# A change to a kernel

A Trainium2 kernel in raw Bass. Each change is traced through the code before it is run; then its result is given, and at the end why.

## The inputs

From the reference program:

~~~python
kernel_name = 'mk_adj_preln_d1_adj_r2_481446'
_drawn_inputs = setup_inputs
def setup_inputs(seed: int=0):
    np.random.seed(seed)
    _w = jnp.asarray
    def _rec_inputs():
        import jax
        import jax.numpy as jnp
        _gk = jax.random.key(seed)
        x = 7.22e-05 + 1 * jax.random.normal(jax.random.fold_in(_gk, 1), (64, 128, 1024), jnp.float32)
        _a = jax.random.bernoulli(jax.random.fold_in(_gk, 2), 0.125, (128, 128))
        _a = jnp.logical_or(_a, jnp.swapaxes(_a, -1, -2))
        _a = jnp.logical_or(_a, jnp.eye(128, dtype=bool))
        _af = _a.astype(jnp.float32)
        _af = _af * jax.random.uniform(jax.random.fold_in(_gk, 3), (128, 128), jnp.float32, 0.05, 0.27663)
        adj = _af
        return (x, adj)
    x, adj = _rec_inputs()
    def _L0_gnn_setup():
        import jax, jax.numpy as jnp
        import numpy as np
        N, B, T = (1024, 16, 128)
        key = jax.random.key(seed)
        k1, k2, k3, k4 = jax.random.split(key, 4)
        x = jax.random.normal(k1, (B, T, N), dtype=jnp.float32)
        weight = jax.random.normal(k2, (T, T), dtype=jnp.float32) * (1.0 / np.sqrt(T))
        bias = jax.random.normal(k3, (T,), dtype=jnp.float32) * 0.01
        u = jax.random.uniform(k4, (N * N, 2), dtype=jnp.float32, minval=1e-06, maxval=1.0 - 1e-06)
        gumbel = -jnp.log(-jnp.log(u))
        return {'x': x, 'weight': weight, 'bias': bias, 'gumbel': gumbel}
    _L0_gnn_all = _L0_gnn_setup()
    _L0_gnn_in = {k: v for k, v in _L0_gnn_all.items() if k in ('bias', 'gumbel')}
    del _L0_gnn_all
    return {'x': x, 'adj': adj, 'L0_gnn_bias': _L0_gnn_in['bias'], 'L0_gnn_gumbel': _L0_gnn_in['gumbel']}
def setup_inputs(seed=0):
    import zlib
    import numpy as np
    out = dict(_drawn_inputs(seed))
    spreads = {}
    factors = {'L0_gnn_bias': 8.0, 'L0_gnn_gumbel': 3.781}
    for name, (base, spread) in spreads.items():
        noise = np.random.default_rng([zlib.crc32(name.encode()), seed]).standard_normal(out[name].shape)
        drawn = base * np.exp(spread * noise) if base else spread * noise
        out[name] = jnp.asarray(drawn.astype(out[name].dtype))
    for name, factor in factors.items():
        out[name] = (out[name] * factor).astype(out[name].dtype)
    return out
~~~

## The kernel

This version passes the check below. Lines that stand in the diff are not repeated here, as marked.

~~~python
from contextlib import ExitStack
import concourse.bass as bass
from concourse import mybir
ALU = mybir.AluOpType
ACT = mybir.ActivationFunctionType
F32 = mybir.dt.float32
# ... lines 7 to 18 stand in the diff
    S = N // P
    H = N // 2
    G = 4
    RING = 4
    STEPS = B // G // RING
    CHUNKS_STEP = S // STEPS
    XB = 4
    assert T == P and B % (G * RING) == 0 and S % STEPS == 0 and CHUNKS_STEP == 2 and B % XB == 0
    x_btn = x.rearrange("b t n -> t b n")
    out_btn = out.rearrange("b t n -> t b n")
    gumbel_rows = gumbel.rearrange("(c p n) k -> p c n k", p=P, n=N)
    bias_col = bias.rearrange("(t a) -> t a", a=1)
    with ExitStack() as ctx:
        top = [16512]
        def place(offset, name, shape, dtype):
            return nc.alloc_sbuf_tensor_at(name, shape, dtype, offset=offset)
        def region(size):
            start = top[0]
            top[0] += size
            return start
        def keep(name, shape, dtype=F32):
            size = 1
            for s in shape[1:]:
                size *= s
            return place(region(-(-size * (2 if dtype in (BF16, F16) else 4) // 32) * 32), name, shape, dtype)
        def sem(name):
            return ctx.enter_context(nc.semaphore(name))
        ROW = 4 * N
# ... lines 47 to 69 stand in the diff
        col_a = keep("col_a", [P, S])
        col_b = keep("col_b", [P, S])
# ... lines 72 to 77 stand in the diff
        self_common = keep("self_common", [P, S])
        all_common = keep("all_common", [P, S])
        max_common = keep("max_common", [P, 1])
        inv_max = keep("inv_max", [P, 1])
        a = region(RING * G * ROW)
        x1 = place(a, "x1", [P, RING, G, N], F32)
        W_hi = place(a, "W_hi", [P, S, N], F32R)
        W_lo = place(a + S * ROW, "W_lo", [P, S, N], F32R)
        b_ = region(S * ROW)
        noise = place(b_, "noise", [P, S, N], F32)
        y = place(b_, "y", [P, N], F32)
# ... lines 89 to 109 stand in the diff
        ps = ctx.enter_context(nc.psum_tensor("ps", [P, 4, N], F32))
        SUM, COLS, ROWS, Y = 0, 1, 2, 3
        consts_ready = sem("consts_ready")
        consts_zero = sem("consts_zero")
# ... lines 114 to 131 stand in the diff
        sumsq_done = sem("sumsq_done")
        col_v_ready = sem("col_v_ready")
        col_sqrt_ready = sem("col_sqrt_ready")
        col_step = sem("col_step")
        diag_ready = sem("diag_ready")
        row_done = sem("row_done")
        feats_ready = sem("feats_ready")
# ... lines 139 to 154 stand in the diff
        x2_in = [sem(f"x2_in{k}") for k in range(XB)]
        h_ready = sem("h_ready")
        h_hi_ready = sem("h_hi_ready")
        h_lo_ready = sem("h_lo_ready")
        y_done = sem("y_done")
        y_ready = sem("y_ready")
        y_hi_ready = sem("y_hi_ready")
        y_lo_ready = sem("y_lo_ready")
        agg_done = sem("agg_done")
        scaled_ready = sem("scaled_ready")
        result_ready = sem("result_ready")
        result_stored = [sem(f"result_stored{k}") for k in range(2)]
        def rows(t):
            return t.rearrange("p (c n) -> p c n", n=P)
# ... lines 169 to 192 stand in the diff
                sp.wait_ge(result_ready, b + 1)
                sp.dma_start(out_btn[:, ds(b, 1), :], result[:, parity:parity + 1]).then_inc(result_stored[parity], 16)
            with sp.Fori(0, B // XB - 1) as i:
                b = i * XB
                for k in range(XB):
                    store(b + k, k % 2)
                    sp.dma_start(x2[:, k:k + 1], x_btn[:, ds(b + k + XB, 1), :]).then_inc(x2_in[k], 16)
            for k in range(XB):
                store(B - XB + k, k % 2)
            for k in range(2):
                sp.wait_ge(result_stored[k], 16 * (B // 2 + 1))
        @block.gpsimd
        def _(pool):
            pool.memset(ident[:], 0.0).then_inc(consts_zero, 1)
            pool.memset(ones[:], 1.0).then_inc(consts_ready, 1)
            pool.memset(zeros[:], 0.0).then_inc(consts_ready, 1)
            pool.wait_ge(consts_zero, 1)
            pool.affine_select(out=ident[:], in_=ident[:], compare_op=ALU.not_equal, fill=1.0, base=0,
# ... lines 211 to 242 stand in the diff
            with pool.Fori(0, B // XB - 1) as i:
                b = i * XB + 3
                for k in range(XB):
                    low_h(b + k + 1)
                    low_y(b + k, (3 + k) % 2)
# ... lines 248 to 287 stand in the diff
                act.copy(h_hi[:], h[:]).then_inc(h_hi_ready, 1)
            def high_y(b, parity):
                act.wait_ge(y_ready, b + 1)
# ... lines 291 to 304 stand in the diff
                    high_h(b, k, i)
                    high_y(b - 1, (k + 1) % 2)
            high_y(B - 1, (B - 1) % 2)
        @block.vector
        def _(dve):
            def refine(v, root, inv, tmp, out_, sem_, n0):
                dve.reciprocal(inv, root).then_inc(sem_, 1)
                dve.wait_ge(sem_, n0 + 1)
                dve.tensor_tensor(tmp[0], inv, inv, ALU.mult).then_inc(sem_, 1)
                dve.wait_ge(sem_, n0 + 2)
                dve.tensor_tensor(tmp[1], tmp[0], v, ALU.mult).then_inc(sem_, 1)
                dve.wait_ge(sem_, n0 + 3)
                dve.tensor_scalar(tmp[2], tmp[1], -0.5, 1.5, ALU.mult, ALU.add).then_inc(sem_, 1)
# ... lines 318 to 348 stand in the diff
            dve.wait_ge(avg_ready, 1)
            dve.tensor_tensor(feats[:], avg[:], ps[:, ROWS], ALU.mult).then_inc(feats_ready, 1)
            dve.wait_ge(noise_made, S)
            for s in range(S):
# ... lines 353 to 389 stand in the diff
                if not (isinstance(b, int) and b == 0):
                    dve.wait_ge(y_hi_ready, b)
                    dve.wait_ge(y_lo_ready, b)
# ... lines 393 to 399 stand in the diff
                                         in1=x2[:, slot], op0=ALU.add, op1=ALU.add).then_inc(result_ready, 1)
# ... lines 401 to 409 stand in the diff
                    b = i * XB + k
                    scale_y(b)
                    finish(b - 1, (k + 1) % 2, (k - 1) % XB, 16 * (i * 2 + (k - 1) // 2 + 1))
# ... lines 413 to 431 stand in the diff
                mm = pe.matmul(ps[:, COLS, s:s + 1], avg_sq[:, s * P:s * P + P], ones[:, 0:1], start=True, stop=True)
            mm.then_inc(sumsq_done, 1)
            def spread_diag(n):
                pe.wait_ge(diag_ready, n)
                for half in range(2):
                    mm = pe.matmul(ps[:, ROWS, half * H:half * H + H], ones[:],
                                   diag[:, half * (S // 2):(half + 1) * (S // 2), :], start=True, stop=True)
                mm.then_inc(row_done, 1)
            spread_diag(1)
            pe.wait_ge(feats_ready, 1)
            for s in range(S):
                if s >= 2:
                    pe.wait_ge(adj_ready, s - 1)
                for half in range(2):
                    mm = pe.matmul(ps[:, s % 2, half * H:half * H + H], feats[:, s * P:s * P + P],
                                   feats[:, half * H:half * H + H], start=True, stop=True)
                mm.then_inc(sim_done, 1)
# ... lines 449 to 472 stand in the diff
                                       nmask[:, c, half * H:half * H + H], start=(c == 0), stop=(c == S - 1))
                mm.then_inc(common_done, 1)
            def project(b):
                pe.wait_ge(h_hi_ready, b + 1)
                pe.wait_ge(h_lo_ready, b + 1)
                if not (isinstance(b, int) and b == 0):
                    pe.wait_ge(y_ready, b)
                for s in range(S):
                    node = slice(s * P, s * P + P)
                    pe.matmul(ps[:, Y, node], h_hi[:, node], w_hi[:], start=True, stop=False)
# ... lines 483 to 517 stand in the diff
                    project(b + k + 1)
                    aggregate(b + k, (1 + k) % 2)
            aggregate(B - 1, (B - 1) % 2)
_INS = ['x', 'adj', 'L0_gnn_bias', 'L0_gnn_gumbel']
_OUTS = [((64, 128, 1024), 'float32')]
def kernel(**inputs):
    import numpy as _np
    import concourse.bacc as _bacc
    from concourse import mybir as _mybir
    from concourse.bass_utils import run_bass_kernel_spmd as _run
    nc = _bacc.Bacc("TRN2", target_bir_lowering=False, num_devices=1)
    arrays, args = {}, []
    for name in _INS:
        a = _np.ascontiguousarray(inputs[name])
        arrays[f"in_{name}_dram"] = a
        args.append(nc.dram_tensor(f"in_{name}_dram", a.shape, _mybir.dt.from_np(a.dtype), kind="ExternalInput").ap())
    for i, (shape, dtype) in enumerate(_OUTS):
        dt = _mybir.dt.from_np(_np.dtype(dtype))
        args.append(nc.dram_tensor(f"out_{i}_dram", shape, dt, kind="ExternalOutput").ap())
    gnn_program(nc, *args)
    r = _run(nc, [arrays], core_ids=[0])
    got = tuple(r.results[0][f"out_{i}_dram"] for i in range(len(_OUTS)))
    return got[0]
~~~

## The check

Each version is built for the chip and then run in the instruction-level simulator with its race detector on. The run must end, and the outputs must be finite and agree with the reference within bounds. A version can fail by a data race, a semaphore race, a deadlock, NaN or inf, wrong values, a read of memory that it has not written, or a refusal by the build. The simulator fills memory that was never written with NaN and refuses most reads of bytes that still belong to an earlier tile.

## Change 1, to the kernel above

~~~diff
--- before.py
+++ after.py
@@ -7,12 +7,17 @@
 F32R = mybir.dt.float32r
 BF16 = mybir.dt.bfloat16
 F16 = mybir.dt.float16
+I32 = mybir.dt.int32
 AX_X = mybir.AxisListType.X
 RMAX = bass.bass_isa.ReduceOp.max
 ds = bass.ds
 EPS = 1e-5
 NORM_MIN = 1e-12
 DEG_MIN = 1e-6
+H_SCALE = 1024.0
+W_TOP = 2.0 ** 14
+W_MIN = 1e-30
+EXPONENT = 0x7F800000
 def gnn_program(nc, x, weight, bias, gumbel, out):
     B, T, N = x.shape
     P = 128
@@ -47,23 +52,30 @@
         ident = keep("ident", [P, P])
         ident_bf = keep("ident_bf", [P, P], BF16)
         ones = keep("ones", [P, P])
-        ones_r = keep("ones_r", [P, 2], F32R)
         zeros = keep("zeros", [P, H])
         w_in = keep("w_in", [P, P])
-        w_hi = keep("w_hi", [P, P], F32R)
-        w_lo = keep("w_lo", [P, P], F32R)
+        w_cols = keep("w_cols", [P, P])
+        w_hi = keep("w_hi", [P, P], F16)
+        w_lo = keep("w_lo", [P, P], F16)
+        w_max = keep("w_max", [P, 1])
+        w_pow = keep("w_pow", [P, 1])
+        w_pow_inv = keep("w_pow_inv", [P, 1])
+        unscale = keep("unscale", [P, 1])
         bias_sb = keep("bias_sb", [P, 1])
-        halves = keep("halves", [P, G, 2, 6])
-        mean_var = keep("mean_var", [P, G, 2])
+        halves = keep("halves", [P, 2, G, 2, 6])
+        mean_var = keep("mean_var", [P, 2, G, 2])
+        waiting = keep("waiting", [P, 1])
+        c_eps, c_neg, c_half, c_three = (keep(f"c_{n}", [P, G]) for n in ("eps", "neg", "half", "three"))
         var_eps = keep("var_eps", [P, G])
-        waiting = keep("waiting", [P, 1])
+        var_half = keep("var_half", [P, G])
+        neg_mean = keep("neg_mean", [P, G])
         stdev = keep("stdev", [P, G])
         inv0 = keep("inv0", [P, G])
         newton_a = keep("newton_a", [P, G])
         newton_b = keep("newton_b", [P, G])
         newton_c = keep("newton_c", [P, G])
-        rstd = keep("rstd", [P, B])
-        shift = keep("shift", [P, B])
+        affine = keep("affine", [P, 2, 2, G])
+        norms = keep("norms", [P, B // G, 2, G])
         col_v = keep("col_v", [P, S])
         col_sqrt = keep("col_sqrt", [P, S])
         col_inv = keep("col_inv", [P, S])
@@ -72,6 +84,7 @@
         col_c = keep("col_c", [P, S])
         inv_norm = keep("inv_norm", [P, S])
         degree = keep("degree", [P, S])
+        degree_n = keep("degree_n", [P, S])
         has_edge = keep("has_edge", [P, S])
         dinv = keep("dinv", [P, S])
         dinv_out = keep("dinv_out", [P, S])
@@ -89,21 +102,25 @@
         y_hi = place(b_ + ROW, "y_hi", [P, 2, N], F32R)
         y_lo = place(b_ + 3 * ROW, "y_lo", [P, 2, N], F32R)
         scaled = place(b_ + 5 * ROW, "scaled", [P, 2, N], F32)
+        adj_t = place(b_ + 4 * ROW, "adj_t", [P, S, N], BF16)
         c_ = region(4 * ROW)
         pairs = place(c_, "pairs", [P, 2, N, 2], F32)
         square = place(c_, "square", [P, 2, N], F32)
-        edges_common = place(c_ + 2 * ROW, "edges_common", [P, 2, N], F16)
+        weights = place(c_ + 2 * ROW, "weights", [P, 2, N], F32)
         adj = place(region(S * N * 2), "adj", [P, S, N], BF16)
         nmask = place(region(S * N * 2), "nmask", [P, S, N], BF16)
         x2 = place(region(XB * ROW), "x2", [P, XB, N], F32)
-        h = place(region(ROW), "h", [P, N], F32)
-        h_hi = place(region(ROW), "h_hi", [P, N], F32R)
-        h_lo = place(region(ROW), "h_lo", [P, N], F32R)
+        hs = region(ROW)
+        share = place(hs, "share", [P, N], F32)
+        h = place(hs, "h", [P, N], F32)
+        h_hi = place(region(ROW // 2), "h_hi", [P, N], F16)
+        h_lo = place(region(ROW // 2), "h_lo", [P, N], F16)
         g_ = region(4 * ROW)
         avg = place(g_, "avg", [P, N], F32)
         avg_sq = place(g_ + ROW, "avg_sq", [P, N], F32)
         feats = place(g_ + 2 * ROW, "feats", [P, N], F32)
         result = place(g_, "result", [P, 2, N], F32)
+        products = place(g_ + 2 * ROW, "products", [P, N], F32)
         dinv_row = place(g_ + 2 * ROW, "dinv_row", [P, N], F32)
         diag = place(g_ + 3 * ROW, "diag", [P, S, P], F32)
         assert top[0] <= nc.sbuf_usable_end
@@ -114,18 +131,24 @@
         params_in = sem("params_in")
         w_hi_ready = sem("w_hi_ready")
         w_lo_ready = sem("w_lo_ready")
-        ones_r_ready = sem("ones_r_ready")
-        x1_in = [sem(f"x1_in{k}") for k in range(RING)]
+        w_turned = sem("w_turned")
+        w_pow_step = sem("w_pow_step")
+        w_cols_ready = sem("w_cols_ready")
+        share_zero = sem("share_zero")
+        x1_in = [[sem(f"x1_in{k}_{pair}") for pair in range(2)] for k in range(RING)]
         pairs_in = [sem(f"pairs_in{k}") for k in range(2)]
         noise_made = sem("noise_made")
         halves_ready = sem("halves_ready")
         mean_var_ready = sem("mean_var_ready")
         var_eps_ready = sem("var_eps_ready")
         stdev_ready = sem("stdev_ready")
+        inv0_ready = sem("inv0_ready")
         newton_step = sem("newton_step")
-        norm_ready = sem("norm_ready")
+        affine_ready = sem("affine_ready")
+        norms_ready = sem("norms_ready")
         h1_ready = sem("h1_ready")
-        h1_summed = sem("h1_summed")
+        pair_summed = [sem(f"pair_summed{pair}") for pair in range(2)]
+        share_summed = sem("share_summed")
         sum_done = sem("sum_done")
         avg_ready = sem("avg_ready")
         avg_sq_ready = sem("avg_sq_ready")
@@ -139,16 +162,17 @@
         sim_done = sem("sim_done")
         adj_ready = sem("adj_ready")
         sym_done = sem("sym_done")
-        nmask_act = sem("nmask_act")
-        nmask_dve = sem("nmask_dve")
+        adj_t_ready = sem("adj_t_ready")
+        nmask_offdiag = sem("nmask_offdiag")
+        nmask_ready = sem("nmask_ready")
         common_done = sem("common_done")
         self_ready = sem("self_ready")
-        edges_all = sem("edges_all")
-        edges_ready = sem("edges_ready")
+        square_all = sem("square_all")
         square_ready = sem("square_ready")
+        degree_ready = sem("degree_ready")
+        weights_ready = sem("weights_ready")
         W_hi_ready = sem("W_hi_ready")
         W_lo_ready = sem("W_lo_ready")
-        deg_done = sem("deg_done")
         max_ready = sem("max_ready")
         dinv_ready = sem("dinv_ready")
         dinv_row_ready = sem("dinv_row_ready")
@@ -169,24 +193,26 @@
         block = ctx.enter_context(nc.Block())
         @block.sync
         def _(sp):
-            def load_group(j, k):
-                sp.dma_start(x1[:, k], x_btn[:, ds((j * RING + k) * G, G), :]).then_inc(x1_in[k], 16)
-            def load_pairs(j, k):
-                sp.dma_start(pairs[:, k], gumbel_rows[:, j * 2 + k]).then_inc(pairs_in[k], 16)
+            def load_pair(start, k, pair):
+                sp.dma_start(x1[:, k, 2 * pair:2 * pair + 2], x_btn[:, ds(start, 2), :]).then_inc(x1_in[k][pair], 16)
             for k in range(RING):
-                load_group(0, k)
+                for pair in range(2):
+                    load_pair(k * G + 2 * pair, k, pair)
                 if k == 0:
                     sp.dma_start(w_in[:], weight).then_inc(params_in, 16)
                     sp.dma_start(bias_sb[:], bias_col).then_inc(params_in, 16)
-                if k % 2:
-                    load_pairs(0, k // 2)
             with sp.Fori(1, STEPS) as j:
                 for k in range(RING):
-                    sp.wait_ge(h1_summed, (j - 1) * RING + k + 1)
-                    load_group(j, k)
-                    if k % 2:
-                        sp.wait_ge(noise_made, (j - 1) * 2 + k // 2 + 1)
-                        load_pairs(j, k // 2)
+                    g = (j - 1) * RING + k
+                    for pair in range(2):
+                        sp.wait_ge(pair_summed[pair], g + 1)
+                        if pair == 0:
+                            sp.wait_ge(share_summed, g + 1)
+                        load_pair((g + RING) * G + 2 * pair, k, pair)
+            for c in range(S):
+                if c >= 2:
+                    sp.wait_ge(noise_made, c - 1)
+                sp.dma_start(pairs[:, c % 2], gumbel_rows[:, c]).then_inc(pairs_in[c % 2], 16)
             for k in range(XB):
                 sp.dma_start(x2[:, k], x_btn[:, k]).then_inc(x2_in[k], 16)
             def store(b, parity):
@@ -211,32 +237,56 @@
                                pattern=[[-1, P]], channel_multiplier=1).then_inc(consts_ready, 1)
             pool.wait_ge(consts_ready, 3)
             pool.tensor_copy(ident_bf[:], ident[:]).then_inc(consts_ready, 1)
-            pool.wait_ge(params_in, 32)
-            pool.wait_ge(w_hi_ready, 1)
-            pool.tensor_tensor(w_lo[:], w_in[:], w_hi[:].bitcast(F32), ALU.subtract).then_inc(w_lo_ready, 1)
+            for tile, value in ((c_eps, EPS), (c_neg, -1.0), (c_half, H_SCALE / 2), (c_three, 1.5 * H_SCALE)):
+                pool.memset(tile[:], value).then_inc(consts_ready, 1)
+            pool.memset(share[:], 0.0).then_inc(share_zero, 1)
+            pool.wait_ge(consts_ready, 8)
+            pool.wait_ge(share_zero, 1)
             with pool.Fori(0, STEPS) as j:
-                for k in range(2):
-                    pool.wait_ge(pairs_in[k], 16 * (j + 1))
-                    pool.tensor_tensor(noise[:, ds(j * 2 + k, 1), :], pairs[:, k:k + 1, :, 1], pairs[:, k:k + 1, :, 0],
-                                       ALU.subtract).then_inc(noise_made, 1)
+                for k in range(RING):
+                    g = j * RING + k
+                    mean, var = (mean_var[:, k % 2, :, n] for n in range(2))
+                    scale, shift = (affine[:, k % 2, n] for n in range(2))
+                    pool.wait_ge(mean_var_ready, (g + 1) * G)
+                    pool.tensor_tensor(var_eps[:], var, c_eps[:], ALU.add).then_inc(var_eps_ready, 1)
+                    pool.tensor_tensor(neg_mean[:], mean, c_neg[:], ALU.mult).then_inc(newton_step, 1)
+                    pool.wait_ge(var_eps_ready, g + 1)
+                    pool.tensor_tensor(var_half[:], var_eps[:], c_half[:], ALU.mult).then_inc(newton_step, 1)
+                    pool.wait_ge(inv0_ready, g + 1)
+                    pool.tensor_tensor(newton_a[:], inv0[:], inv0[:], ALU.mult).then_inc(newton_step, 1)
+                    pool.wait_ge(newton_step, 6 * g + 3)
+                    pool.tensor_tensor(newton_b[:], newton_a[:], var_half[:], ALU.mult).then_inc(newton_step, 1)
+                    pool.wait_ge(newton_step, 6 * g + 4)
+                    pool.tensor_tensor(newton_c[:], c_three[:], newton_b[:], ALU.subtract).then_inc(newton_step, 1)
+                    pool.wait_ge(newton_step, 6 * g + 5)
+                    pool.tensor_tensor(scale, newton_c[:], inv0[:], ALU.mult).then_inc(newton_step, 1)
+                    pool.wait_ge(newton_step, 6 * g + 6)
+                    pool.tensor_tensor(shift, neg_mean[:], scale, ALU.mult).then_inc(affine_ready, 1)
+                    pool.wait_ge(h1_ready, g * G + 1)
+                    pool.tensor_tensor(share[:], share[:], x1[:, k, 0], ALU.add).then_inc(share_summed, 1)
+            for c in range(S):
+                pool.wait_ge(pairs_in[c % 2], 16 * (c // 2 + 1))
+                pool.tensor_tensor(noise[:, c], pairs[:, c % 2, :, 1], pairs[:, c % 2, :, 0],
+                                   ALU.subtract).then_inc(noise_made, 1)
             def low_h(b):
                 pool.wait_ge(h_hi_ready, b + 1)
                 if not (isinstance(b, int) and b == 0):
                     pool.wait_ge(y_done, b)
-                pool.tensor_tensor(h_lo[:], h[:], h_hi[:].bitcast(F32), ALU.subtract).then_inc(h_lo_ready, 1)
+                pool.tensor_tensor(h_lo[:], h[:], h_hi[:], ALU.subtract).then_inc(h_lo_ready, 1)
             def low_y(b, parity):
                 pool.wait_ge(y_hi_ready, b + 1)
                 if not (isinstance(b, int) and b < 2):
                     pool.wait_ge(agg_done, b - 1)
                 pool.tensor_tensor(y_lo[:, parity], y[:], y_hi[:, parity].bitcast(F32),
                                    ALU.subtract).then_inc(y_lo_ready, 1)
-            for s in range(S):
+            low_h(0)
+            for s in range(S):
+                if s == S - 1:
+                    pool.wait_ge(self_ready, S)
+                    pool.partition_all_reduce(all_common[:], self_common[:], P, RMAX).then_inc(max_ready, 1)
                 pool.wait_ge(W_hi_ready, s + 1)
-                pool.tensor_tensor(W_lo[:, s], square[:, s % 2], W_hi[:, s].bitcast(F32),
+                pool.tensor_tensor(W_lo[:, s], weights[:, s % 2], W_hi[:, s].bitcast(F32),
                                    ALU.subtract).then_inc(W_lo_ready, 1)
-            pool.wait_ge(self_ready, S)
-            pool.partition_all_reduce(all_common[:], self_common[:], P, RMAX).then_inc(max_ready, 1)
-            low_h(0)
             for b in range(3):
                 low_h(b + 1)
                 low_y(b, b % 2)
@@ -248,40 +298,38 @@
             low_y(B - 1, (B - 1) % 2)
         @block.scalar
         def _(act):
-            act.wait_ge(params_in, 32)
-            act.copy(w_hi[:], w_in[:]).then_inc(w_hi_ready, 1)
-            act.wait_ge(consts_ready, 1)
-            act.copy(ones_r[:], ones[:, 0:2]).then_inc(ones_r_ready, 1)
-            with act.Fori(0, STEPS) as j:
+            act.wait_ge(w_turned, 2)
+            act.copy(w_hi[:], ps[:, Y, 0:P]).then_inc(w_hi_ready, 1)
+            def stdev_of(g):
+                act.wait_ge(var_eps_ready, g + 1)
+                act.activation(stdev[:], var_eps[:], ACT.Sqrt).then_inc(stdev_ready, 1)
+            def h1(g, k, q):
+                act.activation(x1[:, k, q], x1[:, k, q], ACT.Relu, scale=affine[:, k % 2, 0, q:q + 1],
+                               bias=affine[:, k % 2, 1, q:q + 1]).then_inc(h1_ready, 1)
+            def h1_group(j, k, last=False):
+                g = j * RING + k
+                act.wait_ge(affine_ready, g + 1)
+                for q in range(G):
+                    if q == G - 1 and not last:
+                        stdev_of(g + 1)
+                    h1(g, k, q)
+            stdev_of(0)
+            with act.Fori(0, STEPS - 1) as j:
                 for k in range(RING):
-                    g = j * RING + k
-                    act.wait_ge(var_eps_ready, g + 1)
-                    act.activation(stdev[:], var_eps[:], ACT.Sqrt).then_inc(stdev_ready, 1)
-                    act.wait_ge(norm_ready, g + 1)
-                    for q in range(G):
-                        act.activation(x1[:, k, q], x1[:, k, q], ACT.Relu, scale=rstd[:, ds(g * G + q, 1)],
-                                       bias=shift[:, ds(g * G + q, 1)]).then_inc(h1_ready, 1)
+                    h1_group(j, k)
+            for k in range(RING):
+                h1_group(STEPS - 1, k, last=(k == RING - 1))
             act.wait_ge(sum_done, 1)
-            act.activation(avg_sq[:], ps[:, SUM], ACT.Square, scale=1.0 / B).then_inc(avg_sq_ready, 1)
-            act.activation(avg[:], ps[:, SUM], ACT.Copy, scale=1.0 / B).then_inc(avg_ready, 1)
+            act.activation(avg_sq[:], ps[:, SUM], ACT.Square, scale=1.0 / (B * H_SCALE)).then_inc(avg_sq_ready, 1)
+            act.activation(avg[:], ps[:, SUM], ACT.Copy, scale=1.0 / (B * H_SCALE)).then_inc(avg_ready, 1)
             act.wait_ge(col_v_ready, 1)
             act.activation(col_sqrt[:], col_v[:], ACT.Sqrt).then_inc(col_sqrt_ready, 1)
-            for s in range(S):
-                act.wait_ge(sym_done, s + 1)
-                act.activation(nmask[:, s, 0:H], ps[:, 2 + s % 2, 0:H], ACT.Sign).then_inc(nmask_act, 1)
-            for s in range(S):
-                act.wait_ge(edges_ready, s + 1)
-                if s >= 2:
-                    act.wait_ge(W_lo_ready, s - 1)
-                act.activation(square[:, s % 2], edges_common[:, s % 2], ACT.Square).then_inc(square_ready, 1)
-                act.wait_ge(square_ready, s + 1)
-                act.copy(W_hi[:, s], square[:, s % 2]).then_inc(W_hi_ready, 1)
             def high_h(b, slot, turn):
                 act.wait_ge(x2_in[slot], 16 * (turn + 1))
                 if not (isinstance(b, int) and b == 0):
                     act.wait_ge(h_lo_ready, b)
-                act.activation(h[:], x2[:, slot], ACT.Relu, scale=rstd[:, ds(b, 1)],
-                               bias=shift[:, ds(b, 1)]).then_inc(h_ready, 1)
+                scale, shift = (norms[:, ds(turn, 1), n, slot:slot + 1] for n in range(2))
+                act.activation(h[:], x2[:, slot], ACT.Relu, scale=scale, bias=shift).then_inc(h_ready, 1)
                 act.wait_ge(h_ready, b + 1)
                 if not (isinstance(b, int) and b == 0):
                     act.wait_ge(y_done, b)
@@ -291,14 +339,32 @@
                 if not (isinstance(b, int) and b < 2):
                     act.wait_ge(agg_done, b - 1)
                 act.copy(y_hi[:, parity], y[:]).then_inc(y_hi_ready, 1)
+            act.wait_ge(norms_ready, B // G)
             high_h(0, 0, 0)
+            for s in range(S):
+                act.wait_ge(sym_done, s + 1)
+                act.copy(adj_t[:, s], ps[:, 2 + s % 2]).then_inc(adj_t_ready, 1)
+            for s in range(S):
+                act.wait_ge(common_done, s + 1)
+                if s >= 2:
+                    act.wait_ge(weights_ready, s - 1)
+                    act.wait_ge(degree_ready, s - 1)
+                act.activation(square[:, s % 2], ps[:, s % 2], ACT.Square).then_inc(square_all, 1)
+                if s:
+                    act.wait_ge(weights_ready, s)
+                    act.copy(W_hi[:, s - 1], weights[:, (s - 1) % 2]).then_inc(W_hi_ready, 1)
             act.wait_ge(col_v_ready, 2)
             act.activation(col_sqrt[:], col_v[:], ACT.Sqrt).then_inc(col_sqrt_ready, 1)
-            act.wait_ge(row_done, 2)
-            act.copy(dinv_row[:], ps[:, ROWS]).then_inc(dinv_row_ready, 1)
-            for b in range(3):
-                high_h(b + 1, b + 1, 0)
-                high_y(b, b % 2)
+            act.wait_ge(weights_ready, S)
+            act.copy(W_hi[:, S - 1], weights[:, (S - 1) % 2]).then_inc(W_hi_ready, 1)
+            high_y(0, 0)
+            for b in range(1, 4):
+                high_h(b, b, 0)
+                if b > 1:
+                    high_y(b - 1, (b - 1) % 2)
+                if b == 1:
+                    act.wait_ge(row_done, 2)
+                    act.copy(dinv_row[:], ps[:, ROWS]).then_inc(dinv_row_ready, 1)
             with act.Fori(1, B // XB) as i:
                 for k in range(XB):
                     b = i * XB + k
@@ -318,31 +384,59 @@
                 dve.wait_ge(sem_, n0 + 4)
                 dve.tensor_tensor(out_, tmp[2], inv, ALU.mult).then_inc(sem_, 1)
                 dve.wait_ge(sem_, n0 + 5)
-            with dve.Fori(0, STEPS) as j:
+            dve.wait_ge(w_turned, 1)
+            dve.tensor_reduce(w_max[:], ps[:, Y, 0:P], AX_X, ALU.max, apply_absolute_value=True).then_inc(w_pow_step, 1)
+            dve.wait_ge(w_pow_step, 1)
+            dve.tensor_scalar(w_pow[:], w_max[:], W_MIN, None, ALU.max).then_inc(w_pow_step, 1)
+            dve.wait_ge(w_pow_step, 2)
+            dve.tensor_scalar(w_pow_inv[:].bitcast(I32), w_pow[:].bitcast(I32), EXPONENT, None,
+                              ALU.bitwise_and).then_inc(w_pow_step, 1)
+            dve.wait_ge(w_pow_step, 3)
+            dve.tensor_scalar(unscale[:], w_pow_inv[:], 1.0 / (W_TOP * H_SCALE), None, ALU.mult).then_inc(w_pow_step, 1)
+            dve.reciprocal(w_pow[:], w_pow_inv[:]).then_inc(w_pow_step, 1)
+            dve.wait_ge(w_pow_step, 5)
+            dve.tensor_scalar(w_cols[:], ps[:, Y, 0:P], w_pow[:, 0:1], W_TOP, ALU.mult, ALU.mult).then_inc(w_cols_ready, 1)
+            dve.wait_ge(w_hi_ready, 1)
+            dve.tensor_tensor(w_lo[:], ps[:, Y, 0:P], w_hi[:], ALU.subtract).then_inc(w_lo_ready, 1)
+            def invert(g):
+                dve.wait_ge(stdev_ready, g + 1)
+                dve.reciprocal(inv0[:], stdev[:]).then_inc(inv0_ready, 1)
+            def note(g, parity):
+                dve.wait_ge(affine_ready, g + 1)
+                dve.tensor_scalar(norms[:, ds(g, 1)], affine[:, parity:parity + 1], 1.0, None,
+                                  ALU.mult).then_inc(norms_ready, 1)
+            def statistics(j, k, first=False):
+                g = j * RING + k
+                for q in range(G):
+                    if q % 2 == 0:
+                        dve.wait_ge(x1_in[k][q // 2], 16 * (j + 1))
+                    dve.bn_stats(halves[:, k % 2, q, 0], x1[:, k, q, 0:H]).then_inc(halves_ready, 1)
+                    if q:
+                        dve.wait_ge(halves_ready, (g * G + q) * 2)
+                    dve.bn_stats(halves[:, k % 2, q, 1], x1[:, k, q, H:N]).then_inc(halves_ready, 1)
+                    if q:
+                        dve.bn_aggr(mean_var[:, k % 2, q - 1], halves[:, k % 2, q - 1]).then_inc(mean_var_ready, 1)
+                    if q == 0 and not first:
+                        invert(g - 1)
+                    if q == G - 1 and not first:
+                        note(g - 1, (k - 1) % 2)
+                dve.wait_ge(halves_ready, (g + 1) * G * 2)
+                dve.memset(waiting[:], 0.0)
+                dve.bn_aggr(mean_var[:, k % 2, G - 1], halves[:, k % 2, G - 1]).then_inc(mean_var_ready, 1)
+            for k in range(RING):
+                statistics(0, k, first=(k == 0))
+            with dve.Fori(1, STEPS) as j:
                 for k in range(RING):
-                    g = j * RING + k
-                    dve.wait_ge(x1_in[k], 16 * (j + 1))
-                    for q in range(G):
-                        for half in range(2):
-                            dve.bn_stats(halves[:, q, half], x1[:, k, q, half * H:half * H + H]).then_inc(halves_ready, 1)
-                    dve.wait_ge(halves_ready, (g + 1) * 2 * G)
-                    dve.memset(waiting[:], 0.0)
-                    for q in range(G):
-                        dve.bn_aggr(mean_var[:, q], halves[:, q]).then_inc(mean_var_ready, 1)
-                    dve.wait_ge(mean_var_ready, (g + 1) * G)
-                    dve.tensor_scalar(var_eps[:], mean_var[:, :, 1], EPS, None, ALU.add).then_inc(var_eps_ready, 1)
-                    dve.wait_ge(stdev_ready, g + 1)
-                    refine(var_eps[:], stdev[:], inv0[:], (newton_a[:], newton_b[:], newton_c[:]),
-                           rstd[:, ds(g * G, G)], newton_step, g * 5)
-                    dve.scalar_tensor_tensor(out=shift[:, ds(g * G, G)], in0=mean_var[:, :, 0], scalar=-1.0,
-                                             in1=rstd[:, ds(g * G, G)], op0=ALU.mult, op1=ALU.mult).then_inc(norm_ready, 1)
+                    statistics(j, k)
+            invert(B // G - 1)
+            note(B // G - 1, 1)
             dve.wait_ge(sumsq_done, 1)
             dve.tensor_scalar(col_v[:], ps[:, COLS, 0:S], NORM_MIN ** 2, None, ALU.max).then_inc(col_v_ready, 1)
             dve.wait_ge(col_sqrt_ready, 1)
             cols = (col_a[:], col_b[:], col_c[:])
             refine(col_v[:], col_sqrt[:], col_inv[:], cols, inv_norm[:], col_step, 0)
             ident_rows = ident[:].unsqueeze(1).to_broadcast([P, S, P])
-            dve.wait_ge(consts_ready, 4)
+            dve.wait_ge(consts_ready, 8)
             dve.tensor_tensor(diag[:], ident_rows, inv_norm[:].unsqueeze(2).to_broadcast([P, S, P]),
                               ALU.mult).then_inc(diag_ready, 1)
             dve.wait_ge(row_done, 1)
@@ -353,37 +447,39 @@
                 dve.wait_ge(sim_done, s + 1)
                 dve.tensor_tensor(adj[:, s], ps[:, s % 2], noise[:, s], ALU.is_gt).then_inc(adj_ready, 1)
             for s in range(S):
-                dve.wait_ge(sym_done, s + 1)
-                dve.tensor_scalar(nmask[:, s, H:N], ps[:, 2 + s % 2, H:N], 1.0, None, ALU.min).then_inc(nmask_dve, 1)
+                node = slice(s * P, s * P + P)
+                dve.wait_ge(adj_t_ready, s + 1)
+                dve.tensor_tensor(nmask[:, s], adj[:, s], adj_t[:, s], ALU.max).then_inc(nmask_offdiag, 1)
+                dve.wait_ge(nmask_offdiag, s + 1)
+                dve.tensor_tensor(nmask[:, s, node], nmask[:, s, node], ident_bf[:], ALU.max).then_inc(nmask_ready, 1)
             for s in range(S):
                 node = slice(s * P, s * P + P)
                 dve.wait_ge(common_done, s + 1)
+                dve.tensor_reduce(self_common[:, s:s + 1], ps[:, s % 2, node], AX_X, ALU.max).then_inc(self_ready, 1)
+                dve.wait_ge(square_all, s + 1)
+                dve.scalar_tensor_tensor(out=square[:, s % 2, node], in0=ps[:, s % 2, node], scalar=1.0,
+                                         in1=square[:, s % 2, node], op0=ALU.is_gt,
+                                         op1=ALU.mult).then_inc(square_ready, 1)
+                dve.wait_ge(square_ready, s + 1)
+                dve.tensor_tensor_reduce(products[:], square[:, s % 2], adj_t[:, s], 1.0, 0.0, ALU.mult, ALU.add,
+                                         degree[:, s:s + 1]).then_inc(degree_ready, 1)
                 if s >= 2:
-                    dve.wait_ge(square_ready, s - 1)
-                dve.tensor_tensor(edges_common[:, s % 2], ps[:, s % 2], adj[:, s], ALU.mult).then_inc(edges_all, 1)
-                dve.tensor_reduce(self_common[:, s:s + 1], ps[:, s % 2, node], AX_X, ALU.max).then_inc(self_ready, 1)
-                dve.wait_ge(edges_all, s + 1)
-                dve.scalar_tensor_tensor(out=edges_common[:, s % 2, node], in0=ps[:, s % 2, node], scalar=1.0,
-                                         in1=edges_common[:, s % 2, node], op0=ALU.is_gt,
-                                         op1=ALU.mult).then_inc(edges_ready, 1)
+                    dve.wait_ge(W_lo_ready, s - 1)
+                dve.tensor_tensor(weights[:, s % 2], square[:, s % 2], adj[:, s], ALU.mult).then_inc(weights_ready, 1)
             dve.wait_ge(max_ready, 1)
             dve.tensor_reduce(max_common[:], all_common[:], AX_X, ALU.max).then_inc(col_step, 1)
             dve.wait_ge(col_step, 6)
             dve.reciprocal(inv_max[:], max_common[:]).then_inc(col_step, 1)
             dve.wait_ge(col_step, 7)
-            dve.wait_ge(deg_done, 1)
-            dve.tensor_scalar(degree[:], ps[:, COLS, 0:2 * S:2], inv_max[:, 0:1], None, ALU.mult).then_inc(col_step, 1)
+            dve.wait_ge(degree_ready, S)
+            dve.tensor_scalar(degree_n[:], degree[:], inv_max[:, 0:1], None, ALU.mult).then_inc(col_step, 1)
             dve.wait_ge(col_step, 8)
-            dve.tensor_scalar(col_v[:], degree[:], DEG_MIN, None, ALU.max).then_inc(col_v_ready, 1)
-            dve.tensor_scalar(has_edge[:], degree[:], 0.0, None, ALU.is_gt).then_inc(col_step, 1)
+            dve.tensor_scalar(col_v[:], degree_n[:], DEG_MIN, None, ALU.max).then_inc(col_v_ready, 1)
+            dve.tensor_scalar(has_edge[:], degree_n[:], 0.0, None, ALU.is_gt).then_inc(col_step, 1)
             dve.wait_ge(col_sqrt_ready, 2)
             refine(col_v[:], col_sqrt[:], col_inv[:], cols, inv_norm[:], col_step, 9)
             dve.tensor_tensor(dinv[:], inv_norm[:], has_edge[:], ALU.mult).then_inc(dinv_ready, 1)
             dve.wait_ge(dinv_ready, 1)
-            dve.tensor_scalar(dinv_out[:], dinv[:], inv_max[:, 0:1], None, ALU.mult).then_inc(dinv_ready, 1)
-            dve.wait_ge(dinv_ready, 2)
-            dve.tensor_tensor(diag[:], ident_rows, dinv_out[:].unsqueeze(2).to_broadcast([P, S, P]),
-                              ALU.mult).then_inc(diag_ready, 1)
             dinv_rows = dinv[:].unsqueeze(2).to_broadcast([P, S, P])
             def scale_y(b):
                 dve.wait_ge(y_done, b + 1)
@@ -393,7 +489,8 @@
                 dve.tensor_tensor(rows(y[:]), rows(ps[:, Y]), dinv_rows, ALU.mult).then_inc(y_ready, 1)
             def finish(b, parity, slot, stored):
                 dve.wait_ge(agg_done, b + 1)
-                dve.tensor_tensor(scaled[:, parity], ps[:, parity], dinv_row[:], ALU.mult).then_inc(scaled_ready, 1)
+                dve.scalar_tensor_tensor(out=scaled[:, parity], in0=ps[:, parity], scalar=unscale[:, 0:1],
+                                         in1=dinv_row[:], op0=ALU.mult, op1=ALU.mult).then_inc(scaled_ready, 1)
                 dve.wait_ge(scaled_ready, b + 1)
                 dve.wait_ge(result_stored[parity], stored)
                 dve.scalar_tensor_tensor(out=result[:, parity], in0=scaled[:, parity], scalar=bias_sb[:, 0:1],
@@ -401,9 +498,15 @@
             dve.nop().then_inc(result_stored[0], 16)
             dve.nop().then_inc(result_stored[1], 16)
             scale_y(0)
+            dve.tensor_scalar(dinv_out[:], dinv[:], inv_max[:, 0:1], None, ALU.mult).then_inc(dinv_ready, 1)
+            dve.wait_ge(dinv_ready, 2)
+            dve.tensor_tensor(diag[:], ident_rows, dinv_out[:].unsqueeze(2).to_broadcast([P, S, P]),
+                              ALU.mult).then_inc(diag_ready, 1)
+            scale_y(1)
             dve.wait_ge(dinv_row_ready, 1)
             for b in range(3):
-                scale_y(b + 1)
+                if b:
+                    scale_y(b + 1)
                 finish(b, b % 2, b, 16 * (b // 2 + 1))
             with dve.Fori(1, B // XB) as i:
                 for k in range(XB):
@@ -413,19 +516,29 @@
             finish(B - 1, (B - 1) % 2, XB - 1, 16 * ((B - 1) // 2 + 1))
         @block.tensor
         def _(pe):
+            def turn(src):
+                pe.transpose(ps[:, Y, 0:P], src, ident[:]).then_inc(w_turned, 1)
             pe.wait_ge(consts_ready, 4)
             for half in range(2):
                 pe.matmul(ps[:, SUM, half * H:half * H + H], ident[:], zeros[:], start=True, stop=False)
+            pe.wait_ge(params_in, 32)
+            turn(w_in[:])
+            pe.wait_ge(w_cols_ready, 1)
+            turn(w_cols[:])
             with pe.Fori(0, STEPS) as j:
                 for k in range(RING):
-                    for q in range(G):
-                        pe.wait_ge(h1_ready, (j * RING + k) * G + q + 1)
+                    g = j * RING + k
+                    for q in range(1, G):
+                        pe.wait_ge(h1_ready, g * G + q + 1)
                         for half in range(2):
                             mm = pe.matmul(ps[:, SUM, half * H:half * H + H], ident[:],
                                            x1[:, k, q, half * H:half * H + H], start=False, stop=False)
-                    mm.then_inc(h1_summed, 1)
+                        if q % 2:
+                            mm.then_inc(pair_summed[q // 2], 1)
+            pe.wait_ge(share_summed, B // G)
             for half in range(2):
-                mm = pe.matmul(ps[:, SUM, half * H:half * H + H], ident[:], zeros[:], start=False, stop=True)
+                mm = pe.matmul(ps[:, SUM, half * H:half * H + H], ident[:], share[:, half * H:half * H + H],
+                               start=False, stop=True)
             mm.then_inc(sum_done, 1)
             pe.wait_ge(avg_sq_ready, 1)
             for s in range(S):
@@ -449,24 +562,15 @@
             pe.wait_ge(adj_ready, S)
             for s in range(S):
                 if s >= 2:
-                    pe.wait_ge(nmask_act, s - 1)
-                    pe.wait_ge(nmask_dve, s - 1)
-                for half in range(2):
-                    bank = ps[:, 2 + s % 2, half * H:half * H + H]
-                    mine = range(half * (S // 2), (half + 1) * (S // 2))
-                    for d in mine:
-                        block_d = bank[:, (d - mine[0]) * P:(d - mine[0] + 1) * P]
-                        pe.matmul(block_d, adj[:, d, s * P:s * P + P], ident_bf[:], start=(d == mine[0]), stop=False)
-                        if d == s:
-                            pe.matmul(block_d, ident_bf[:], ident_bf[:], start=False, stop=False)
-                    mm = pe.matmul(bank, ident_bf[:], adj[:, s, half * H:half * H + H], start=False, stop=True)
+                    pe.wait_ge(adj_t_ready, s - 1)
+                for d in range(S):
+                    mm = pe.matmul(ps[:, 2 + s % 2, d * P:d * P + P], adj[:, d, s * P:s * P + P], ident_bf[:],
+                                   start=True, stop=True)
                 mm.then_inc(sym_done, 1)
-            pe.wait_ge(nmask_act, S)
-            pe.wait_ge(nmask_dve, S)
+            pe.wait_ge(nmask_ready, S)
             for s in range(S):
                 if s >= 2:
-                    pe.wait_ge(edges_ready, s - 1)
-                    pe.wait_ge(self_ready, s - 1)
+                    pe.wait_ge(square_ready, s - 1)
                 for c in range(S):
                     for half in range(2):
                         mm = pe.matmul(ps[:, s % 2, half * H:half * H + H], nmask[:, c, s * P:s * P + P],
@@ -483,35 +587,30 @@
                     pe.matmul(ps[:, Y, node], h_hi[:, node], w_lo[:], start=False, stop=False)
                     mm = pe.matmul(ps[:, Y, node], h_lo[:, node], w_hi[:], start=False, stop=True)
                 mm.then_inc(y_done, 1)
-            def aggregate(b, parity):
+            def aggregate(b, parity, first=False):
                 pe.wait_ge(y_hi_ready, b + 1)
-                pe.wait_ge(y_lo_ready, b + 1)
                 if not (isinstance(b, int) and b < 2):
                     pe.wait_ge(scaled_ready, b - 1)
                 for s in range(S):
-                    node = slice(s * P, s * P + P)
-                    for y_part, W_part in ((y_hi, W_hi), (y_hi, W_lo), (y_lo, W_hi)):
+                    if first:
+                        pe.wait_ge(W_lo_ready, s + 1)
+                    for W_part in (W_hi, W_lo):
                         for half in range(2):
-                            mm = pe.matmul(ps[:, parity, half * H:half * H + H], y_part[:, parity, node],
-                                           W_part[:, s, half * H:half * H + H],
-                                           start=(s == 0 and y_part is y_hi and W_part is W_hi),
-                                           stop=(s == S - 1 and y_part is y_lo))
+                            pe.matmul(ps[:, parity, half * H:half * H + H], y_hi[:, parity, s * P:s * P + P],
+                                      W_part[:, s, half * H:half * H + H],
+                                      start=(s == 0 and W_part is W_hi), stop=False)
+                pe.wait_ge(y_lo_ready, b + 1)
+                for s in range(S):
+                    for half in range(2):
+                        mm = pe.matmul(ps[:, parity, half * H:half * H + H], y_lo[:, parity, s * P:s * P + P],
+                                       W_hi[:, s, half * H:half * H + H], start=False, stop=(s == S - 1))
                 mm.then_inc(agg_done, 1)
             pe.wait_ge(w_lo_ready, 1)
             project(0)
-            pe.wait_ge(W_hi_ready, S)
-            pe.wait_ge(W_lo_ready, S)
-            pe.wait_ge(ones_r_ready, 1)
-            for s in range(S):
-                for c in range(S):
-                    for part in (W_hi, W_lo):
-                        mm = pe.matmul(ps[:, COLS, 2 * s:2 * s + 2], part[:, c, s * P:s * P + P], ones_r[:],
-                                       start=(c == 0 and part is W_hi), stop=(c == S - 1 and part is W_lo))
-            mm.then_inc(deg_done, 1)
+            project(1)
+            pe.wait_ge(square_ready, S)
+            aggregate(0, 0, first=True)
             spread_diag(2)
-            project(1)
-            pe.wait_ge(edges_ready, S)
-            aggregate(0, 0)
             with pe.Fori(0, (B - 2) // 2) as i:
                 b = i * 2 + 1
                 for k in range(2):
~~~

### Trace

**1. Hunks.**
- Constants: `H_SCALE`, `W_TOP`, `W_MIN`, `EXPONENT`.
- Tiles: fp16 `w_hi`/`w_lo`/`h_hi`/`h_lo`; two-slot `halves`, `mean_var`, `affine`; `norms`; `adj_t` over noise chunks 4..7; `weights` beside `square`; `share` over `h`; `products` over `feats`.
- SP: x1 loads in pairs; gumbel loads after them.
- Pool: Newton step, `share` sum, noise, reordered `low_h(0)`, all-reduce before `W_lo[7]`.
- ACT: `w_hi` from PSUM, `stdev_of` ahead of q=3, `adj_t` copies, `square`, late `W_hi`.
- DVE: weight scaling, `statistics`/`invert`/`note`, `nmask`, degree by fused reduce, `unscale`.
- PE: two transposes into Y, share matmul, plain adjacency transpose, reordered start.

**2. Space.** `h_hi` and `h_lo` lose 2 KiB each, and `share` shares bytes with `h`. `rstd`+`shift` (512 B) become `norms` (16·2·4·4 = 512 B). The other additions are little over 1 KiB, so the total falls.

**3. Weight scaling.** PE turns `w_in` into bank 6 once `params_in` is 32. `w_pow_step` runs reduce 1, max 2, and 3, unscale 4, reciprocal 5, with waits 1, 2, 3, 5. `turn(w_cols)` overwrites bank 6 after `w_cols_ready`, which its last reader increments. ACT reads at `w_turned` 2, and DVE reads the same bank only after `w_hi_ready`.

Values: each row max lands in [2^14, 2^15), inside fp16. A normalized h is at most about 32, times 1024 gives 32768, also inside. `unscale` is 2^e/(2^14·1024) on the output-feature partition, the partition of the aggregate. Is the integer immediate taken as raw bits? The operands are int32 views, and the Trainium skill says a bit-vector immediate is a raw 32-bit pattern. That supports an exact exponent mask.

**4. First phase, counts.** Pool makes six `newton_step` increments per group: neg_mean, var_half, a, b, c, scale. Waits 6g+3..6g+6 match. For g=0 the scale is (1536 − inv²·v·512)·inv = 1024·rstd, and `shift` is −mean times that. `avg` divides by B·1024.

Can group g+1 overwrite `var_eps` while ACT reads it? Pool passed `inv0_ready` g+1, which follows `stdev` g. `inv0` g+1 waits for `stdev_ready` g+2, hence `var_eps` g+1, which Pool issues after the 6g+6 wait. `affine` slot g+2 needs `inv0_ready` g+3, from a Sqrt issued after all of `h1(g)`; the ACT queue is FIFO. `note(g)` precedes `invert(g+2)` on DVE. `mean_var` g+2 starts after `invert(g+1)`, which needs Pool to have finished group g's reads.

**5. First phase, deadlock and reload.** ACT stops at `stdev_of(g+1)` before h1 q=3 of g. That needs statistics of g+1, whose slot reload needs only group g−3 summed. Pool's `share` add needs h1 q=0 of g, already issued. At g=15 `last` skips the Sqrt.

Reload of pair 0 waits for PE (q=1) and `share_summed` (q=0); pair 1 waits for q=3, PE in order after q=2. Notes number 15 in statistics plus one, meeting `norms_ready` 16. `share` is zeroed under `share_zero`; successive adds are separated by later Pool semaphore waits. `h` overwrites it only after ACT saw `sum_done`.

**6. Noise and `adj_t`.** Pair slots reload after `noise_made` c−1, counts 16·(c//2+1). `adj_t` overlays noise[4..7]; `sym_done` follows `adj_ready` 8, so every noise read is over. It also overlaps `y_lo` slot 1 and `scaled`; those follow `y_ready`, which DVE raises after its last `adj_t` read.

**7. Adjacency algebra.** Each 128-column matmul has start and stop both true and nothing accumulates, so clearing the bank's bits costs no data. `nmask` is max(A, Aᵀ) with the identity on the diagonal block, as the sign form gave. Degree of n was the column sum of A·c²; the new row sum is Aᵀ·c² with c symmetric. The mask on the node block is the same.

**8. Square loop.** PE's s waits for `square_ready` s−1, covering both readers of slot s−2. ACT's s≥2 waits for `weights_ready` and `degree_ready` s−1; DVE waits for `W_lo_ready` s−1 before refilling weights. At s=7: `W_lo_ready` 6 needs W_hi[5], copied at ACT s=6. Pool reaches the all-reduce after W_lo[6], whose W_hi is copied at ACT s=7. No cycle.

One doubt: after `common_done` s+1, ACT's Square reads all of `ps[:, s % 2]` while DVE's `tensor_reduce` reads its node block, and no wait separates them. The Trainium skill says two engines reading one bank × quadrant at once collide on silicon. No bytes are written by either. The old nmask split kept engines in separate banks here. Whether the detector counts read against read is not shown; this stays open as the largest risk.

**9. Tail.** `low_h(0)` needs `high_h(0)`, issued before the `adj_t` copies. PE does project(0), project(1): the latter needs `y_ready` 1, `h_hi` 2 (ACT after `high_y(0)`) and `h_lo` 2 (Pool after W_lo[7], whose W_hi precedes `high_y(0)`). aggregate(0) needs `y_lo` 1, then spread_diag(2) needs `diag_ready` 2, set after `scale_y(0)`. ACT then copies `dinv_row`; DVE's scale_y(1) is already fed. project(2) needs `y_ready` 2 and `h` from ACT b=2. All are met.

`dinv_row` over `products` follows all degree work. `col_step` keeps its 6, 7, 8, 9 sequence.

**10. Operand forms.** `norms[:, ds(turn, 1), n, slot:slot + 1]` is [P,1,1], one value per partition; turn and slot pick batch 4·turn+slot correctly. DVE's two-input instructions take at most one PSUM input each. Pool touches only SBUF.

**11. Weighing.** No missing wait, miscount, stale alias or scale error follows from the lines. The riskiest new access is ACT's Square beside DVE's reduce; against PE's writes it is closed by `pe.wait_ge(square_ready, s - 1)`, leaving only read against read. The forecast is a pass, with a bank conflict as the chief alternative.

Verdict before the run: it passes the check (chance of passing: 66 in 100).

### Result

The version failed with a data race.

~~~text
PsumBankConflict: PSUM bank conflict (core 0): Activation READ(ps) and the earlier DVE READ(ps) both use PSUM bank 0, partitions 0-31, and nothing orders them: the earlier instruction is DVE instruction #280 and engine Activation is only synchronized with DVE instructions through #279.
Prior Instruction I-1255 : DVE TensorReduce wait:S[common_done]>=1 out=[dt.float32@self_common_91_set:[[8, 128], [1, 1]]] in=[dt.float32@ps_set:[[4096, 128], [1, 128]]] op=AluOpType.max axis=AxisListType.X  update:S[self_ready]++1
Current Instruction I-691 : ACT Activation wait:S[common_done]>=1 out=[dt.float32@square_105_set:[[2048, 128], [1, 1024]]] in=[dt.float32@ps_set:[[4096, 128], [1, 1024]], 0, 1, 0] func=ActivationFunctionType.Square  update:S[square_all]++1
~~~

## Trying a fix

Step 8 left this open: ACT #I-691 (Square, bank 0) and DVE #280 (TensorReduce) both wait only for `common_done` 1. Moving the existing `square_all` wait above the reduce orders it after Square without a new semaphore.

~~~diff
--- before.py
+++ after.py
@@ -456,6 +456,6 @@
                 node = slice(s * P, s * P + P)
                 dve.wait_ge(common_done, s + 1)
+                dve.wait_ge(square_all, s + 1)
                 dve.tensor_reduce(self_common[:, s:s + 1], ps[:, s % 2, node], AX_X, ALU.max).then_inc(self_ready, 1)
-                dve.wait_ge(square_all, s + 1)
                 dve.scalar_tensor_tensor(out=square[:, s % 2, node], in0=ps[:, s % 2, node], scalar=1.0,
                                          in1=square[:, s % 2, node], op0=ALU.is_gt,
~~~

Both DVE reads of `ps[:, s % 2]` now follow ACT's Square of that chunk, and the next Square uses the other slot's banks. Square never waits for the same chunk's reduce, so no cycle arises, and no count changes. The reduce still precedes `square_ready`, which guards PE's overwrite. The remaining risk is a fault in the tail or in the values that the early stop hid; a pass is expected. Chance of passing: 82 in 100.

The patched version passed the check.

The run confirms that no conflict remains under the check and that the values agree; the patched version was not run on a chip. The patch cures the fault: each chunk's reduce now follows the Square on its banks. Of "Both DVE reads", the `scalar_tensor_tensor` already followed `square_all`. What is given up is the overlap of reduce and Square. An ACT wait for `self_ready` at `s + 1` would be another place.

## Why change 1 failed

The deciding rule is in the Trainium skill: two engines must not access one PSUM bank and quadrant at the same time, reads against reads included. The run bears it out.

On a chip. The skill page reports that ScalarE-read with VectorE-read raised `PSUM_COLLISION` on every measured execute, mostly with wrong data. This kernel on a chip: not run.

Before the change only DVE read `ps` in this loop; ACT squared `edges_common` in SBUF after `edges_ready`.

The trace in hindsight. Step 8 found the exact pair and then left it open: "Whether the detector counts read against read is not shown". It had just cited the rule on two engines at one bank and quadrant, and that was enough to make the pair the finding. "No bytes are written by either" has no bearing, because the rule goes by bank and quadrant.

Step 8 also says that the old `nmask` split kept the engines in separate banks "here". That split stood in the `sym_done` loop; in the `common_done` loop ACT did not read PSUM at all.

Step 11 is false in its opening claim, "No missing wait, miscount, stale alias or scale error follows from the lines": the wait that orders Square and reduce was missing. The wait `pe.wait_ge(square_ready, s - 1)` does close the risk against PE's writes, as step 11 says, but it does not order ACT's Square and DVE's reduce of the same chunk. The absence of a cycle in step 8 holds, and the patched version ran to its end.

To carry over. When a change gives a second engine a PSUM access, a read or a write, check that a semaphore orders it against every other engine's access to the same bank and quadrant, reads included. Two waits on the same producer's increment order neither reader against the other.
